# A change to a kernel

A Trainium2 kernel in raw Bass. Each change is traced through the code before it is run; then its result is given, and at the end why.

## The kernel

This version passes the check below. Parts that the changes do not touch are left out, as marked.

~~~python
from contextlib import ExitStack
import concourse.bass as bass
from concourse import mybir
F32 = mybir.dt.float32
BF16 = mybir.dt.bfloat16
F16 = mybir.dt.float16
U32 = mybir.dt.uint32
I32 = mybir.dt.int32
ALU = mybir.AluOpType
ACT = mybir.ActivationFunctionType
AX_X = mybir.AxisListType.X
P = 128
EPS = 1e-5
LOG_TINY = -87.33654
BIG = 4096.0
def xattn_moe_kernel(nc, x, ctx_in, Wq, bq, Wk, bk, Wv, bv, gate_w, gate_b, w1, b1, w2, b2, out):
    B, SQ, D = x.shape
    SKV = ctx_in.shape[1]
    E, _, H = w1.shape
    N = B * SQ
    I = SQ // P
    T = B * I
    S = E - 1
    J = S + T
    C = H // P
    SCALE = 1.0 / float(D) ** 0.5
    EXT = D + E
    ROW = EXT + 2
    RING = 8
    NB2 = E * D // P
    LOG_I, LOG_T, LOG_SQ = (n.bit_length() - 1 for n in (I, T, SQ))
    assert D == P and H == C * P and SKV <= P and B == 2 and E == 8 and T == S + 1
    assert (I, T, SQ) == (1 << LOG_I, 1 << LOG_T, 1 << LOG_SQ)
    rows_dram = nc.dram_tensor("token_rows", [N, ROW], F32).ap()
    b2_dram = nc.dram_tensor("b2_parts", [3, E * D], BF16).ap()
    with ExitStack() as ctx:
        def sb(name, shape, dt=F32):
            return ctx.enter_context(nc.sbuf_tensor(name, shape, dt))
        def sem(name):
            return ctx.enter_context(nc.semaphore(name))
        bank = [ctx.enter_context(nc.psum_tensor(f"bank{i}", [P, 512], F32)) for i in range(8)]
        x_sb = sb("x_sb", [P, B, I, EXT])
        ctx_sb = sb("ctx_sb", [SKV, B, D])
        wq_sb, wk_sb, wv_sb = sb("wq_sb", [P, D]), sb("wk_sb", [P, D]), sb("wv_sb", [P, D])
        bq_sb, bk_sb, bv_sb = sb("bq_sb", [P, 1]), sb("bk_sb", [P, 1]), sb("bv_sb", [1, D])
        bv_col = sb("bv_col", [P, 1])
        gw_sb, gb_sb = sb("gw_sb", [P, E]), sb("gb_sb", [P, E])
        w1_sb = sb("w1_sb", [P, S, H])
        w2_sb = sb("w2_sb", [P, S, C, D])
        b1_sb, b1T = sb("b1_sb", [E * C, P]), sb("b1T", [P, E, C])
        w1_more, w2_more = sb("w1_more", [P, T, H]), sb("w2_more", [P, T, C, D])
        b1_more, b2_more = sb("b1_more", [P, T, C]), sb("b2_more", [3, T, D], BF16)
        b2_sb = sb("b2_sb", [P, NB2])
        ident = sb("ident", [P, P])
        centre = sb("centre", [P, P])
        before = sb("before", [P, P], BF16)
        ones_bf = sb("ones_bf", [P, P], BF16)
# ... lines 58 to 73 left out
        stats, mv, varp, rstd = sb("stats", [P, T, 6]), sb("mv", [P, T, 2]), sb("varp", [P, T]), sb("rstd", [P, T])
        std = sb("std", [P, T])
        shift, mean_n = sb("shift", [P, T]), sb("mean_n", [P, T])
        xn, xT = sb("xn", [P, B, I, D]), sb("xT", [P, B, I, P])
        p_sb, pn_sb = sb("p_sb", [P, B, I, SKV]), sb("pn_sb", [P, B, I, SKV])
        smax, nsmax, ssum, sinv = (sb(n, [P, B, I]) for n in ("smax", "nsmax", "ssum", "sinv"))
        pT = sb("pT", [SKV, B, I, P])
# ... lines 81 to 103 left out
        emptyv = sb("emptyv", [P, J])
        row_int, part_p, part_b, part_i, part_pb = (sb(n, [P, J], I32) for n in ("row_int", "part_p", "part_b", "part_i", "part_pb"))
        part_ie = sb("part_ie", [P, J])
        part = sb("part", [P, 3, NB2], BF16)
        rest = sb("rest", [P, 2, NB2])
        b2_rows = sb("b2_rows", [3, E * D], BF16)
        gat = sb("gat", [P, J, ROW])
        xs, xsT = sb("xs", [P, 2, D]), sb("xsT", [P, 2, P])
        hT = sb("hT", [P, 2, C, P])
        y_sb = sb("y_sb", [P, J, D])
        x_loaded = [sem(f"x_loaded{b}") for b in range(B)]
        ctx_loaded, wq_loaded, wk_loaded, wv_loaded = (sem(n) for n in (
            "ctx_loaded", "wq_loaded", "wk_loaded", "wv_loaded"))
        bk_loaded, gate_loaded, experts_loaded, b1_loaded = (sem(n) for n in (
            "bk_loaded", "gate_loaded", "experts_loaded", "b1_loaded"))
        bq_loaded, gw_loaded, bv_col_loaded = sem("bq_loaded"), sem("gw_loaded"), sem("bv_col_loaded")
        b2_loaded, b2_stored, b2_ready = sem("b2_loaded"), sem("b2_stored"), sem("b2_ready")
        pool_chain, dve_chain = sem("pool_chain"), sem("dve_chain")
        ident_ready, consts_ready, centre_ready, ones_bf_ready, ones_row_ready, warm_ready = (sem(n) for n in (
            "ident_ready", "consts_ready", "centre_ready", "ones_bf_ready", "ones_row_ready", "warm_ready"))
# ... lines 124 to 128 left out
        act_xn_ready, dve_xn_ready, xT_ps, xT_ready = sem("act_xn_ready"), sem("dve_xn_ready"), sem("xT_ps"), sem("xT_ready")
        s_ps, max_ready, p_ready, pT_ps, pT_ready = (sem(n) for n in (
            "s_ps", "max_ready", "p_ready", "pT_ps", "pT_ready"))
        pn_ready, x1_ps, stats_ready = sem("pn_ready"), sem("x1_ps"), sem("stats_ready")
        xg_ready, x1_ready, zd_ready, ez_ready = (sem(n) for n in ("xg_ready", "x1_ready", "zd_ready", "ez_ready"))
        pick_ready, weight_ready, esum_ready = sem("pick_ready"), sem("weight_ready"), sem("esum_ready")
        lo_f_ready, away_ready, act_hot_ready = sem("lo_f_ready"), sem("away_ready"), sem("act_hot_ready")
        lo_ready, pool_hot_ready, means_ready = sem("lo_ready"), sem("pool_hot_ready"), sem("means_ready")
        chosen_ready, rank_ps, hot_ready, slot_ps = (sem(n) for n in (
            "chosen_ready", "rank_ps", "hot_ready", "slot_ps"))
        parts_ready, rows_ready, rows_stored = sem("parts_ready"), sem("rows_ready"), sem("rows_stored")
        src_ready, dst_ready, table_ready = sem("src_ready"), sem("dst_ready"), sem("table_ready")
        gathered = [sem(f"gathered{k}") for k in range(RING)]
        more_loaded = [sem(f"more_loaded{k}") for k in range(T)]
        late_stored = [sem(f"late_stored{j}") for j in range(T, J)]
        xs_ready, xsT_ps, xsT_ready, y_ps, y_ready, y_stored = (sem(n) for n in (
            "xs_ready", "xsT_ps", "xsT_ready", "y_ps", "y_ready", "y_stored"))
        act_h_ps, act_h_ready, dve_h_ps, dve_h_ready = (sem(n) for n in (
            "act_h_ps", "act_h_ready", "dve_h_ps", "dve_h_ready"))
        x_dram = x.rearrange("b (p i) d -> b p i d", i=I)
        rows_store = rows_dram.rearrange("(p t) c -> p t c", t=T)
        out_dram = out.rearrange("b s d -> (b s) d")
        s_bank, pT_bank, xT_bank = [bank[0], bank[1]], [bank[2], bank[3]], [bank[6], bank[7]]
        def s_tile(b, i, n=SKV + E):
            return s_bank[b][:, i * (SKV + E):i * (SKV + E) + n]
        def x1_tile(b, i):
            return bank[4 + 2 * b + i // 2][:, (i % 2) * EXT:(i % 2 + 1) * EXT]
        def w1_of(j, c):
            return (w1_sb[:, j] if j < S else w1_more[:, j - S])[:, c * P:(c + 1) * P]
        def w2_of(j, c):
            return w2_sb[:, j, c, :] if j < S else w2_more[:, j - S, c, :]
        def b1_of(j, c):
            return b1T[:, j + 1, c:c + 1] if j < S else b1_more[:, j - S, c:c + 1]
        def b2_of(j):
            return b2_rows[:, (j + 1) * D:(j + 2) * D] if j < S else b2_more[:, j - S, :]
        xsT_bank = [bank[6], bank[0]]
        act_h_bank, dve_h_bank = [bank[4], bank[2]], [bank[5], bank[3]]
        y_bank = [bank[7], bank[1]]
        HALF = C // 2
        ACT_XN = 1
        POOL_HOT, ACT_HOT = 3, 2
        WARM = [28, 9, 0, 14, 4, 2, 0, 50, 34, 34, 2]
        def is_a_tile(eng, tiles, j):
            return eng.If(tiles > j)
        block = ctx.enter_context(nc.Block())
        @block.sync
        def _(sp):
            sp.dma_start(x_sb[:, 0, :, 0:D], x_dram[0]).then_inc(x_loaded[0], 16)
            sp.dma_start(ctx_sb[:, :, :], ctx_in.rearrange("b s d -> s b d")).then_inc(ctx_loaded, 16)
            sp.dma_start(wq_sb[:, :], Wq).then_inc(wq_loaded, 16)
            sp.dma_start(x_sb[:, 1, :, 0:D], x_dram[1]).then_inc(x_loaded[1], 16)
            sp.dma_start(bq_sb[:, :], bq.rearrange("(d a) -> d a", a=1)).then_inc(bq_loaded, 16)
            sp.dma_start(wv_sb[:, :], Wv).then_inc(wv_loaded, 16)
            sp.dma_start(bv_col[:, :], bv.rearrange("(d a) -> d a", a=1)).then_inc(bv_col_loaded, 16)
            sp.dma_start(bv_sb[:, :], bv.rearrange("(a d) -> a d", a=1)).then_inc(wv_loaded, 16)
            sp.dma_start(gb_sb[:, :], gate_b.rearrange("(a e) -> a e", a=1).to_broadcast([P, E])).then_inc(gate_loaded, 16)
            sp.dma_start(b2_sb[:, :], b2.rearrange("e d -> (e d)").rearrange("(p f) -> p f", p=P)).then_inc(b2_loaded, 16)
            sp.dma_start(b1_sb[:, :], b1.rearrange("e (c q) -> (e c) q", q=P)).then_inc(b1_loaded, 16)
            for lo_e, hi_e in ((1, E // 2), (E // 2, E)):
                sp.dma_start(w1_sb[:, lo_e - 1:hi_e - 1], w1[lo_e:hi_e].rearrange("e d h -> d e h")).then_inc(experts_loaded, 16)
                for e in range(lo_e, hi_e):
                    sp.dma_start(w2_sb[:, e - 1], w2[e].rearrange("(c p) d -> p c d", p=P)).then_inc(experts_loaded, 16)
            sp.wait_ge(parts_ready, 1)
            sp.dma_start(b2_dram.rearrange("j (p f) -> p j f", p=P), part[:, :, :]).then_inc(b2_stored, 16)
            sp.wait_ge(b2_stored, 16)
            sp.dma_start(b2_rows[:, :], b2_dram).then_inc(b2_ready, 16)
            for b in range(B):
                sp.wait_ge(x1_ready, 2 * (b + 1))
                sp.dma_start(rows_store[:, b * I:(b + 1) * I, 0:EXT], rows[:, b, :, 0:EXT]).then_inc(rows_stored, 16)
            sp.wait_ge(means_ready, B)
            sp.wait_ge(rows_ready, 1)
            sp.dma_start(rows_store[:, :, EXT:], rows[:, :, :, EXT:].rearrange("p b i c -> p (b i) c")).then_inc(rows_stored, 16)
            sp.wait_ge(table_ready, 1)
            tiles = sp.value_load(table[0:1, T:T + 1], min_val=T, max_val=J)
            def fetch_weights(k):
                e = sp.value_load(table[0:1, k:k + 1], min_val=0, max_val=E - 1)
                here = more_loaded[k]
                sp.dma_start(w1_more[:, k, :], w1[bass.ds(e, 1)].rearrange("e d h -> d (e h)")).then_inc(here, 16)
                sp.dma_start(w2_more[:, k], w2[bass.ds(e, 1)].rearrange("e (c p) d -> p (e c) d", p=P)).then_inc(here, 16)
                sp.dma_start(b1_more[:, k, :], b1T[:, bass.ds(e, 1), :].rearrange("p e c -> p (e c)")).then_inc(here, 16)
                sp.dma_start(b2_more[:, k, :], b2_dram.rearrange("j (e d) -> j e d", e=E)[:, bass.ds(e, 1)]
                             .rearrange("j e d -> j (e d)")).then_inc(here, 16)
            sp.wait_ge(gathered[1], 16)
            fetch_weights(0)
            with ExitStack() as more:
                for j in range(T, J):
                    more.enter_context(sp.If(tiles > j))
                    fetch_weights(j - S)
            sp.wait_ge(y_stored, 16 * T)
            with ExitStack() as more:
                for j in range(T, J):
                    more.enter_context(sp.If(tiles > j))
                    sp.wait_ge(late_stored[j - T], 16)
        @block.gpsimd
        def _(pool):
            made = [0]
            def step(ins):
                made[0] += 1
                ins.then_inc(pool_chain, 1)
# ... lines 228 to 242 left out
            def inverse_root(src, dst, b, at):
                pool.wait_ge(var_ready, at)
                t = slice(b * I, (b + 1) * I)
                pool.tensor_tensor(dst[:, t], src[:, t], half[:, :], ALU.pow).then_inc(rstd_ready, 1)
# ... lines 247 to 257 left out
                last = pool.iota(at, pattern=pattern, base=base, channel_multiplier=scale,
                                 allow_small_or_imprecise_dtypes=True)
            last.then_inc(consts_ready, 1)
            pool.wait_ge(b2_loaded, 16)
            step(pool.tensor_copy(part[:, 0], b2_sb[:, :]))
            pool.wait_ge(pool_chain, made[0])
            step(pool.tensor_tensor(rest[:, 0], b2_sb[:, :], part[:, 0], ALU.subtract))
            pool.wait_ge(pool_chain, made[0])
            step(pool.tensor_copy(part[:, 1], rest[:, 0]))
            pool.wait_ge(pool_chain, made[0])
            step(pool.tensor_tensor(rest[:, 1], rest[:, 0], part[:, 1], ALU.subtract))
            pool.wait_ge(pool_chain, made[0])
            pool.tensor_copy(part[:, 2], rest[:, 1]).then_inc(parts_ready, 1)
            for b in range(B):
                inverse_root(varp2, rstd2, b, B + b + 1)
            pool.wait_ge(weight_ready, 1)
            step(pool.tensor_tensor(weighted[:, :], weight[:, :], rstd2[:, :], ALU.mult))
            pool.wait_ge(pool_chain, made[0])
            pool.wait_ge(esum_ready, 1)
            pool.tensor_tensor(rows[:, :, :, EXT + 1], weighted[:, :].rearrange("p (b i) -> p b i", b=B),
                               inv_esum[:, :].rearrange("p (b i) -> p b i", b=B), ALU.mult).then_inc(rows_ready, 1)
            pool.wait_ge(lo_ready, 1)
            for t in range(T - POOL_HOT, T):
                ins = pool.tensor_scalar(lo_hot[:, t, :], lo_iota[:, :], lo[:, t:t + 1], None, ALU.is_equal)
            ins.then_inc(pool_hot_ready, 1)
            def gather(j):
                pool.indirect_dma_start(gat[:, j, :], None, rows_dram,
                                        bass.IndirectOffsetOnAxis(src_row[:, j:j + 1], 0)).then_inc(gathered[j % RING], 16)
            def scatter(j):
                pool.wait_ge(y_ready, j + 1)
                pool.indirect_dma_start(out_dram, bass.IndirectOffsetOnAxis(dst_row[:, j:j + 1], 0), y_sb[:, j, :], None,
                                        bounds_check=N - 1, oob_is_err=False).then_inc(
                                            y_stored if j < T else late_stored[j - T], 16)
# ... lines 291 to 297 left out
            def gather_ahead(j):
                pool.wait_ge(gathered[j % RING], 16 * (j // RING))
                gather(j)
# ... lines 301 to 313 left out
        def _(act):
            act.wait_ge(warm_ready, 1)
            act.activation(warm[:, :], warm[:, :], ACT.Exp)
            act.dma_start(wk_sb[:, :], Wk).then_inc(wk_loaded, 16)
            act.dma_start(bk_sb[:, :], bk.rearrange("(d a) -> d a", a=1)).then_inc(bk_loaded, 16)
            act.dma_start(gw_sb[:, :], gate_w).then_inc(gw_loaded, 16)
            act.wait_ge(ctxT_ps, 1)
            act.copy(ctxT[:, :, :], bank[0][:, 0:B * SKV].rearrange("p (b s) -> p b s", b=B)).then_inc(ctxT_ready, 1)
            act.wait_ge(kT_ps, 1)
            act.wait_ge(bk_loaded, 16)
            act.activation(kT[:, :, :], bank[2][:, 0:B * SKV].rearrange("p (b s) -> p b s", b=B), ACT.Identity,
                           bias=bk_sb[:, 0:1]).then_inc(kT_ready, 1)
            def normalize(b):
                act.wait_ge(x_loaded[b], 16)
                act.wait_ge(shift_ready, b + 1)
                for i in range(ACT_XN):
                    t = b * I + i
                    act.activation(xn[:, b, i], x_sb[:, b, i, 0:D], ACT.Identity, bias=shift[:, t:t + 1],
                                   scale=rstd[:, t:t + 1]).then_inc(act_xn_ready, 1)
            normalize(0)
            act.wait_ge(xT_ps, 1)
            act.copy(xT[:, 0], xT_bank[0][:, :].rearrange("p (i q) -> p i q", i=I)).then_inc(xT_ready, 1)
            act.wait_ge(sw_ps, 1)
            act.copy(score_w[:, :, 0:SKV], bank[3][:, 0:B * SKV].rearrange("p (b s) -> p b s", b=B)).then_inc(
                score_w_ready, 1)
            act.wait_ge(vT_ps, 1)
            act.wait_ge(bv_col_loaded, 16)
            act.activation(vT[:, :, :], bank[2][:, 0:B * SKV].rearrange("p (b s) -> p b s", b=B), ACT.Identity,
                           bias=bv_col[:, 0:1]).then_inc(vT_ready, 1)
            normalize(1)
            def exp_scores(b):
                act.wait_ge(max_ready, b + 1)
                for i in range(I):
                    act.activation(p_sb[:, b, i], s_tile(b, i, SKV), ACT.Exp, bias=nsmax[:, b, i:i + 1], scale=SCALE,
                                   accum_out=ssum[:, b, i:i + 1]).then_inc(p_ready, 1)
            exp_scores(0)
            exp_scores(1)
            act.wait_ge(pT_ps, 2)
            act.wait_ge(pT_ready, 1)
            act.copy(pT[:, 1], pT_bank[1][0:SKV, :].rearrange("p (i q) -> p i q", i=I)).then_inc(pT_ready, 1)
            for k in range(2 * B):
                act.wait_ge(stats_ready, k + 1)
# ... lines 356 to 367 left out
            def copy_xsT(j):
                act.wait_ge(xsT_ps, j + 1)
                act.copy(xsT[:, j % 2], xsT_bank[j % 2][:, 0:P]).then_inc(xsT_ready, 1)
            def relu_half(j):
                if j >= S:
                    act.wait_ge(more_loaded[j - S], 64)
                act.wait_ge(act_h_ps, j + 1)
                for c in range(HALF):
                    act.activation(hT[:, j % 2, c], act_h_bank[j % 2][:, c * P:(c + 1) * P], ACT.Relu,
                                   bias=b1_of(j, c)).then_inc(act_h_ready, 1)
            act.wait_ge(table_ready, 1)
            tiles = act.value_load(table[0:1, T:T + 1], min_val=T, max_val=J)
            def step_and_next(j):
                if j + 1 < T:
                    copy_xsT(j + 1)
                    relu_half(j)
                elif j + 1 < J:
                    with act.If(tiles > j + 1):
                        copy_xsT(j + 1)
                        relu_half(j)
                        step_and_next(j + 1)
                    with act.Else():
                        relu_half(j)
                else:
                    relu_half(j)
# ... lines 393 to 396 left out
        def _(dve):
            made = [0]
            def step(ins):
                made[0] += 1
                ins.then_inc(dve_chain, 1)
                return made[0]
            def settled(at=None):
                dve.wait_ge(dve_chain, made[0] if at is None else at)
            def over_e(a, n=E):
                return a.unsqueeze(2).to_broadcast([a.shape[0], a.shape[1], n])
            def over_t(a, n=T):
                return a.unsqueeze(1).to_broadcast([a.shape[0], n, a.shape[1]])
            def variance(src, b, stats, mv, varp):
                for i in range(I):
                    last = step(dve.bn_stats(stats[:, b * I + i, :], src(i)))
                for i in range(I):
                    settled(last - I + 1 + i)
                    step(dve.bn_aggr(mv[:, b * I + i, :], stats[:, b * I + i, :]))
                settled()
                t = slice(b * I, (b + 1) * I)
                dve.tensor_scalar(varp[:, t], mv[:, t, 1], EPS, None, ALU.add).then_inc(var_ready, 1)
            def row_shift(b):
                ts = slice(b * I, (b + 1) * I)
                dve.wait_ge(rstd_ready, b + 1)
                step(dve.tensor_tensor(mean_n[:, ts], mv[:, ts, 0], rstd[:, ts], ALU.mult))
                settled()
                dve.tensor_scalar(shift[:, ts], mean_n[:, ts], -1.0, 1.0, ALU.mult, ALU.add).then_inc(shift_ready, 1)
            def normalize(t):
                dve.tensor_scalar(xn[:, t // I, t % I], x_sb[:, t // I, t % I, 0:D], rstd[:, t:t + 1], shift[:, t:t + 1],
                                  ALU.mult, ALU.add).then_inc(dve_xn_ready, 1)
            dve.memset(warm[:, :], 0.0).then_inc(warm_ready, 1)
            dve.wait_ge(x_loaded[0], 16)
            variance(lambda i: x_sb[:, 0, i, 0:D], 0, stats, mv, varp)
            row_shift(0)
            dve.wait_ge(shift_ready, 1)
            for t in range(ACT_XN, I):
# ... lines 433 to 435 left out
            settled()
            dve.wait_ge(wqT_ps, 1)
            dve.tensor_scalar(wqT[:, :], bank[1][:, 0:P], bq_share[:, 0:1], None, ALU.add).then_inc(wqT_ready, 1)
            dve.wait_ge(gwc_ps, 1)
            dve.tensor_copy(score_w[:, :, SKV:], over_t(bank[4][:, 0:E], B)).then_inc(gwc_ready, 1)
            dve.wait_ge(x_loaded[1], 16)
            variance(lambda i: x_sb[:, 1, i, 0:D], 1, stats, mv, varp)
            row_shift(1)
            dve.wait_ge(shift_ready, 2)
            for t in range(I + ACT_XN, T):
                normalize(t)
            step(dve.tensor_tensor(std[:, :], varp[:, :], rstd[:, :], ALU.mult))
            def row_max(b):
                dve.wait_ge(s_ps, b + 1)
                step(dve.tensor_reduce(smax[:, b], s_bank[b][:, 0:I * (SKV + E)].rearrange(
                    "p (i s) -> p i s", i=I)[:, :, 0:SKV], AX_X, ALU.max))
                settled()
                dve.tensor_scalar(nsmax[:, b], smax[:, b], -SCALE, None, ALU.mult).then_inc(max_ready, 1)
            def softmax(b):
                dve.wait_ge(p_ready, I * (b + 1))
                step(dve.reciprocal(sinv[:, b], ssum[:, b]))
                dve.tensor_tensor(x_sb[:, b, :, D:], s_bank[b][:, 0:I * (SKV + E)].rearrange(
                    "p (i s) -> p i s", i=I)[:, :, SKV:], over_e(std[:, b * I:(b + 1) * I]), ALU.mult).then_inc(xg_ready, 1)
                settled()
                dve.tensor_tensor(pn_sb[:, b], p_sb[:, b], over_e(sinv[:, b], SKV), ALU.mult).then_inc(pn_ready, 1)
            row_max(0)
            dve.wait_ge(xT_ps, 2)
            dve.wait_ge(xT_ready, 1)
            dve.tensor_copy(xT[:, 1], xT_bank[1][:, :].rearrange("p (i q) -> p i q", i=I)).then_inc(xT_ready, 1)
            dve.wait_ge(v_ps, 1)
            dve.tensor_copy(v_sb[:, :, :], bank[3][0:SKV, 0:B * EXT].rearrange("p (b d) -> p b d", b=B))
            dve.tensor_copy(b1T[:, :, :], bank[3][:, B * EXT:B * EXT + E * C].rearrange("p (e c) -> p e c", c=C)).then_inc(v_ready, 1)
            softmax(0)
            row_max(1)
            dve.wait_ge(pT_ps, 1)
            dve.tensor_copy(pT[:, 0], pT_bank[0][0:SKV, :].rearrange("p (i q) -> p i q", i=I)).then_inc(pT_ready, 1)
            softmax(1)
            for b in range(B):
                for i in range(I):
# ... lines 475 to 477 left out
                    if i % 2 == 1:
                        ins.then_inc(stats_ready, 1)
                for i in range(I):
                    t = b * I + i
# ... lines 482 to 485 left out
                ts = slice(b * I, (b + 1) * I)
                dve.tensor_scalar(varp2[:, ts], mv2[:, ts, 1], EPS, None, ALU.add).then_inc(var_ready, 1)
                dve.tensor_copy(rows[:, b, :, EXT], mv2[:, ts, 0]).then_inc(means_ready, 1)
            dve.wait_ge(gate_loaded, 16)
# ... lines 490 to 578 left out
            settled()
            dve.tensor_tensor(dst_row[:, :], part_pb[:, :], part_ie[:, :], ALU.add).then_inc(dst_ready, 1)
            def scale_rows(j):
                dve.wait_ge(gathered[j % RING], 16 * (j // RING + 1))
                dve.tensor_scalar(xs[:, j % 2], gat[:, j, 0:D], gat[:, j, EXT:EXT + 1], gat[:, j, EXT + 1:EXT + 2], ALU.subtract,
                                  ALU.mult).then_inc(xs_ready, 1)
            def relu_half(j):
                if j >= S:
                    dve.wait_ge(more_loaded[j - S], 64)
                dve.wait_ge(dve_h_ps, j + 1)
                for c in range(HALF, C):
                    dve.tensor_scalar(hT[:, j % 2, c], dve_h_bank[j % 2][:, (c - HALF) * P:(c - HALF + 1) * P],
                                      b1_of(j, c), 0.0, ALU.add, ALU.max).then_inc(dve_h_ready, 1)
            def add_residual(j):
                dve.wait_ge(y_ps, j + 1)
                dve.tensor_tensor(y_sb[:, j, :], y_bank[j % 2][:, 0:D], gat[:, j, 0:D], ALU.add).then_inc(y_ready, 1)
            def step_and_next(j):
                if j + 1 < T:
                    scale_rows(j + 1)
                    relu_half(j)
                    if j:
                        add_residual(j - 1)
                elif j + 1 < J:
                    with dve.If(tiles > j + 1):
                        scale_rows(j + 1)
                        relu_half(j)
                        add_residual(j - 1)
                        step_and_next(j + 1)
                    with dve.Else():
                        finish(j)
                else:
                    finish(j)
            def finish(j):
                relu_half(j)
                add_residual(j - 1)
                add_residual(j)
            dve.wait_ge(table_ready, 1)
            tiles = dve.value_load(table[0:1, T:T + 1], min_val=T, max_val=J)
            scale_rows(0)
            for j in range(T):
                step_and_next(j)
        @block.tensor
        def _(pe):
            def keep_warm(n, to):
                for _ in range(n):
                    pe.matmul(to[:, 0:P], ones_bf[:, :], ones_bf[:, :], start=True, stop=True)
            pe.wait_ge(ones_bf_ready, 1)
            keep_warm(WARM[0], bank[7])
            pe.wait_ge(ident_ready, 1)
            pe.wait_ge(ctx_loaded, 16)
            for b in range(B):
                ins = pe.transpose(bank[0][:, b * SKV:(b + 1) * SKV], ctx_sb[:, b, :], ident[0:SKV, 0:SKV])
            ins.then_inc(ctxT_ps, 1)
            keep_warm(WARM[1], bank[7])
            pe.wait_ge(wk_loaded, 16)
# ... lines 634 to 641 left out
            def transpose_x(b):
                for i in range(I):
                    if i < ACT_XN:
                        pe.wait_ge(act_xn_ready, b * ACT_XN + i + 1)
                    else:
                        pe.wait_ge(dve_xn_ready, b * (I - ACT_XN) + i - ACT_XN + 1)
                    ins = pe.transpose(xT_bank[b][:, i * P:(i + 1) * P], xn[:, b, i], ident[:, :])
                ins.then_inc(xT_ps, 1)
            keep_warm(WARM[10], bank[7])
            transpose_x(0)
            pe.wait_ge(kT_ready, 1)
            pe.wait_ge(wqT_ready, 1)
            pe.matmul(bank[3][:, 0:B * SKV], wqT[:, :], kT[:, :, :].rearrange("p b s -> p (b s)"),
                      start=True, stop=True).then_inc(sw_ps, 1)
            def scores(b):
                pe.wait_ge(xT_ready, b + 1)
                for i in range(I):
                    ins = pe.matmul(s_tile(b, i), xT[:, b, i], score_w[:, b], start=True, stop=True)
                ins.then_inc(s_ps, 1)
            pe.wait_ge(wv_loaded, 32)
            pe.matmul(bank[2][:, 0:B * SKV], wv_sb[:, :], ctxT_all, start=True, stop=True).then_inc(vT_ps, 1)
            pe.wait_ge(gwc_ready, 1)
            pe.wait_ge(score_w_ready, 1)
            scores(0)
            pe.wait_ge(ones_row_ready, 1)
            for b in range(B):
                o = bank[3][0:SKV, b * EXT:b * EXT + D]
                pe.matmul(o, ctxT[:, b, :], wv_sb[:, :], start=True, stop=False)
# ... lines 670 to 673 left out
            for b in range(B):
                ins = pe.matmul(bank[3][0:SKV, b * EXT + D:(b + 1) * EXT], vT[:, b, :], score_w[:, b, SKV:],
                                start=True, stop=True)
            ins.then_inc(v_ps, 1)
            transpose_x(1)
            keep_warm(WARM[3], bank[6])
            scores(1)
            def transpose_p(b):
                pe.wait_ge(pn_ready, b + 1)
                for i in range(I):
                    ins = pe.transpose(pT_bank[b][0:SKV, i * P:(i + 1) * P], pn_sb[:, b, i], ident[:, :])
                ins.then_inc(pT_ps, 1)
            def add_x(b):
                pe.wait_ge(xg_ready, b + 1)
                for i in range(I):
                    pe.matmul(x1_tile(b, i), ident[:, :], x_sb[:, b, i, :], start=i % 2 == 0, stop=False,
                              skip_group_check=True)
            def attend(b):
                pe.wait_ge(pT_ready, b + 1)
                for i in range(I):
                    ins = pe.matmul(x1_tile(b, i), pT[:, b, i], v_sb[:, b], start=False, stop=True, skip_group_check=True)
                    if i % 2 == 1:
                        ins.then_inc(x1_ps, 1)
            keep_warm(WARM[4], xT_bank[0])
            transpose_p(0)
            add_x(0)
            pe.wait_ge(v_ready, 1)
            attend(0)
            keep_warm(WARM[5], bank[6])
            transpose_p(1)
            add_x(1)
            attend(1)
            keep_warm(WARM[7], bank[2])
            pe.wait_ge(consts_ready, 1)
# ... lines 708 to 715 left out
            pe.matmul(rank, before[:, :], chosen[:, :, :].rearrange("p t e -> p (t e)"), start=False, stop=True,
                      skip_group_check=True).then_inc(rank_ps, 1)
            keep_warm(WARM[8], bank[0])
            pe.wait_ge(hot_ready, 1)
            pe.wait_ge(pool_hot_ready, 1)
            pe.wait_ge(act_hot_ready, ACT_HOT)
            for t in range(T):
                ins = pe.matmul(bank[3][:, 0:2 * J], lo_hot[:, t, :], hit[:, t].rearrange("p a j -> p (a j)"),
                                start=t == 0, stop=t == T - 1)
            ins.then_inc(slot_ps, 1)
            def turn_x(j):
                pe.wait_ge(xs_ready, j + 1)
                pe.transpose(xsT_bank[j % 2][:, 0:P], xs[:, j % 2], ident[:, :]).then_inc(xsT_ps, 1)
            def layer1(j):
                if j >= S:
                    pe.wait_ge(more_loaded[j - S], 64)
                pe.wait_ge(xsT_ready, j + 1)
                for c in range(C):
                    to, at, done = ((act_h_bank, c, act_h_ps) if c < HALF else (dve_h_bank, c - HALF, dve_h_ps))
                    ins = pe.matmul(to[j % 2][:, at * P:(at + 1) * P], w1_of(j, c), xsT[:, j % 2], start=True, stop=True)
                    if c in (HALF - 1, C - 1):
                        ins.then_inc(done, 1)
            def layer2(j):
                if j >= 2:
                    pe.wait_ge(y_ready, j - 1)
                for c in range(C):
                    if c < HALF:
                        pe.wait_ge(act_h_ready, HALF * j + c + 1)
                    else:
                        pe.wait_ge(dve_h_ready, (C - HALF) * j + c - HALF + 1)
                    pe.matmul(y_bank[j % 2][:, 0:D], hT[:, j % 2, c], w2_of(j, c), start=c == 0, stop=False)
                pe.matmul(y_bank[j % 2][:, 0:D], ones_bf[0:3, :], b2_of(j), start=False, stop=True).then_inc(y_ps, 1)
            def step_and_next(j):
                layer1(j)
                if j + 1 < T:
                    turn_x(j + 1)
                    if j:
                        layer2(j - 1)
                elif j + 1 < J:
                    with pe.If(tiles > j + 1):
                        turn_x(j + 1)
                        layer2(j - 1)
                        step_and_next(j + 1)
                    with pe.Else():
                        layer2(j - 1)
                        layer2(j)
                else:
                    layer2(j - 1)
                    layer2(j)
            pe.wait_ge(b2_ready, 16)
            pe.wait_ge(experts_loaded, 16 * (2 + S))
            pe.wait_ge(table_ready, 1)
            tiles = pe.value_load(table[0:1, T:T + 1], min_val=T, max_val=J)
# ... lines 769 to 772 left out
_INS = ['x', 'ctx_1024', 'L0_xattn_Wq', 'L0_xattn_bq', 'L0_xattn_Wk', 'L0_xattn_bk', 'L0_xattn_Wv', 'L0_xattn_bv',
        'L0_ffn_gate_w', 'L0_ffn_gate_b', 'L0_ffn_w1', 'L0_ffn_b1', 'L0_ffn_w2', 'L0_ffn_b2']
def kernel(**inputs):
# ... lines 776 to 781 left out
    for name in _INS:
        a = _np.ascontiguousarray(inputs[name])
        arrays[f"in_{name}"] = a
        args.append(nc.dram_tensor(f"in_{name}", a.shape, _mybir.dt.from_np(a.dtype), kind="ExternalInput").ap())
    shape = inputs['x'].shape
    args.append(nc.dram_tensor("out_0", shape, _mybir.dt.float32, kind="ExternalOutput").ap())
# ... lines 788 to 791 left out
~~~

## The check

Each version is built for the chip and then run in the instruction-level simulator with its race detector on. The run must end, and the outputs must be finite and agree with the reference within bounds. A version can fail by a data race, a semaphore race, a deadlock, NaN or inf, wrong values, a read of memory that it has not written, or a refusal by the build. The simulator fills memory that was never written with NaN and refuses most reads of bytes that still belong to an earlier tile. The race detector takes semaphore waits and drains, with what follows from them, as order. Queue order serves between TensorE's matmuls and transposes, except in the row-tile case below; on another engine it does not order a compute instruction's write after an earlier compute instruction's read, whatever the distance. It also counts as data races, when nothing orders them, two engines on one PSUM bank and 32-partition quadrant, reads included; two matmuls from different row tiles of one tiling mode into one bank and quadrant; and two Pool instructions in which different Q7 cores both read or both write the same 16 partitions, the cores being counted from each operand's start partition. A wait on an engine's compute instruction covers its earlier compute instructions. Most reads of SBUF or PSUM bytes last written under another tensor's name are refused, padding included.

## Change 1, to the kernel above

~~~diff
--- before.py
+++ after.py
@@ -27,12 +27,10 @@
     EXT = D + E
     ROW = EXT + 2
     RING = 8
-    NB2 = E * D // P
     LOG_I, LOG_T, LOG_SQ = (n.bit_length() - 1 for n in (I, T, SQ))
     assert D == P and H == C * P and SKV <= P and B == 2 and E == 8 and T == S + 1
     assert (I, T, SQ) == (1 << LOG_I, 1 << LOG_T, 1 << LOG_SQ)
     rows_dram = nc.dram_tensor("token_rows", [N, ROW], F32).ap()
-    b2_dram = nc.dram_tensor("b2_parts", [3, E * D], BF16).ap()
     with ExitStack() as ctx:
         def sb(name, shape, dt=F32):
             return ctx.enter_context(nc.sbuf_tensor(name, shape, dt))
@@ -49,8 +47,7 @@
         w2_sb = sb("w2_sb", [P, S, C, D])
         b1_sb, b1T = sb("b1_sb", [E * C, P]), sb("b1T", [P, E, C])
         w1_more, w2_more = sb("w1_more", [P, T, H]), sb("w2_more", [P, T, C, D])
-        b1_more, b2_more = sb("b1_more", [P, T, C]), sb("b2_more", [3, T, D], BF16)
-        b2_sb = sb("b2_sb", [P, NB2])
+        b1_more, b2_more = sb("b1_more", [P, T, C]), sb("b2_more", [P, T, D])
         ident = sb("ident", [P, P])
         centre = sb("centre", [P, P])
         before = sb("before", [P, P], BF16)
@@ -104,12 +101,11 @@
         emptyv = sb("emptyv", [P, J])
         row_int, part_p, part_b, part_i, part_pb = (sb(n, [P, J], I32) for n in ("row_int", "part_p", "part_b", "part_i", "part_pb"))
         part_ie = sb("part_ie", [P, J])
-        part = sb("part", [P, 3, NB2], BF16)
-        rest = sb("rest", [P, 2, NB2])
-        b2_rows = sb("b2_rows", [3, E * D], BF16)
+        b2_wide = sb("b2_wide", [P, S, D])
         gat = sb("gat", [P, J, ROW])
         xs, xsT = sb("xs", [P, 2, D]), sb("xsT", [P, 2, P])
         hT = sb("hT", [P, 2, C, P])
+        xb2 = sb("xb2", [P, 2, D])
         y_sb = sb("y_sb", [P, J, D])
         x_loaded = [sem(f"x_loaded{b}") for b in range(B)]
         ctx_loaded, wq_loaded, wk_loaded, wv_loaded = (sem(n) for n in (
@@ -117,7 +113,7 @@
         bk_loaded, gate_loaded, experts_loaded, b1_loaded = (sem(n) for n in (
             "bk_loaded", "gate_loaded", "experts_loaded", "b1_loaded"))
         bq_loaded, gw_loaded, bv_col_loaded = sem("bq_loaded"), sem("gw_loaded"), sem("bv_col_loaded")
-        b2_loaded, b2_stored, b2_ready = sem("b2_loaded"), sem("b2_stored"), sem("b2_ready")
+        b2_loaded = sem("b2_loaded")
         pool_chain, dve_chain = sem("pool_chain"), sem("dve_chain")
         ident_ready, consts_ready, centre_ready, ones_bf_ready, ones_row_ready, warm_ready = (sem(n) for n in (
             "ident_ready", "consts_ready", "centre_ready", "ones_bf_ready", "ones_row_ready", "warm_ready"))
@@ -136,13 +132,14 @@
         lo_ready, pool_hot_ready, means_ready = sem("lo_ready"), sem("pool_hot_ready"), sem("means_ready")
         chosen_ready, rank_ps, hot_ready, slot_ps = (sem(n) for n in (
             "chosen_ready", "rank_ps", "hot_ready", "slot_ps"))
-        parts_ready, rows_ready, rows_stored = sem("parts_ready"), sem("rows_ready"), sem("rows_stored")
+        rows_ready, rows_stored = sem("rows_ready"), sem("rows_stored")
         src_ready, dst_ready, table_ready = sem("src_ready"), sem("dst_ready"), sem("table_ready")
         gathered = [sem(f"gathered{k}") for k in range(RING)]
         more_loaded = [sem(f"more_loaded{k}") for k in range(T)]
         late_stored = [sem(f"late_stored{j}") for j in range(T, J)]
         xs_ready, xsT_ps, xsT_ready, y_ps, y_ready, y_stored = (sem(n) for n in (
             "xs_ready", "xsT_ps", "xsT_ready", "y_ps", "y_ready", "y_stored"))
+        xb2_ready = sem("xb2_ready")
         act_h_ps, act_h_ready, dve_h_ps, dve_h_ready = (sem(n) for n in (
             "act_h_ps", "act_h_ready", "dve_h_ps", "dve_h_ready"))
         x_dram = x.rearrange("b (p i) d -> b p i d", i=I)
@@ -160,38 +157,34 @@
         def b1_of(j, c):
             return b1T[:, j + 1, c:c + 1] if j < S else b1_more[:, j - S, c:c + 1]
         def b2_of(j):
-            return b2_rows[:, (j + 1) * D:(j + 2) * D] if j < S else b2_more[:, j - S, :]
+            return b2_wide[:, j, :] if j < S else b2_more[:, j - S, :]
         xsT_bank = [bank[6], bank[0]]
         act_h_bank, dve_h_bank = [bank[4], bank[2]], [bank[5], bank[3]]
         y_bank = [bank[7], bank[1]]
         HALF = C // 2
         ACT_XN = 1
         POOL_HOT, ACT_HOT = 3, 2
-        WARM = [28, 9, 0, 14, 4, 2, 0, 50, 34, 34, 2]
+        WARM = [28, 9, 0, 0, 8, 8, 0, 50, 34, 34, 2]
         def is_a_tile(eng, tiles, j):
             return eng.If(tiles > j)
         block = ctx.enter_context(nc.Block())
         @block.sync
         def _(sp):
             sp.dma_start(x_sb[:, 0, :, 0:D], x_dram[0]).then_inc(x_loaded[0], 16)
-            sp.dma_start(ctx_sb[:, :, :], ctx_in.rearrange("b s d -> s b d")).then_inc(ctx_loaded, 16)
-            sp.dma_start(wq_sb[:, :], Wq).then_inc(wq_loaded, 16)
             sp.dma_start(x_sb[:, 1, :, 0:D], x_dram[1]).then_inc(x_loaded[1], 16)
+            sp.dma_start(bk_sb[:, :], bk.rearrange("(d a) -> d a", a=1)).then_inc(bk_loaded, 16)
             sp.dma_start(bq_sb[:, :], bq.rearrange("(d a) -> d a", a=1)).then_inc(bq_loaded, 16)
-            sp.dma_start(wv_sb[:, :], Wv).then_inc(wv_loaded, 16)
+            sp.dma_start(gw_sb[:, :], gate_w).then_inc(gw_loaded, 16)
             sp.dma_start(bv_col[:, :], bv.rearrange("(d a) -> d a", a=1)).then_inc(bv_col_loaded, 16)
             sp.dma_start(bv_sb[:, :], bv.rearrange("(a d) -> a d", a=1)).then_inc(wv_loaded, 16)
             sp.dma_start(gb_sb[:, :], gate_b.rearrange("(a e) -> a e", a=1).to_broadcast([P, E])).then_inc(gate_loaded, 16)
-            sp.dma_start(b2_sb[:, :], b2.rearrange("e d -> (e d)").rearrange("(p f) -> p f", p=P)).then_inc(b2_loaded, 16)
             sp.dma_start(b1_sb[:, :], b1.rearrange("e (c q) -> (e c) q", q=P)).then_inc(b1_loaded, 16)
             for lo_e, hi_e in ((1, E // 2), (E // 2, E)):
                 sp.dma_start(w1_sb[:, lo_e - 1:hi_e - 1], w1[lo_e:hi_e].rearrange("e d h -> d e h")).then_inc(experts_loaded, 16)
                 for e in range(lo_e, hi_e):
                     sp.dma_start(w2_sb[:, e - 1], w2[e].rearrange("(c p) d -> p c d", p=P)).then_inc(experts_loaded, 16)
-            sp.wait_ge(parts_ready, 1)
-            sp.dma_start(b2_dram.rearrange("j (p f) -> p j f", p=P), part[:, :, :]).then_inc(b2_stored, 16)
-            sp.wait_ge(b2_stored, 16)
-            sp.dma_start(b2_rows[:, :], b2_dram).then_inc(b2_ready, 16)
+            sp.dma_start(b2_wide[:, :, :], b2[1:].rearrange("e d -> (e d)").rearrange("(a f) -> a f", a=1)
+                         .to_broadcast([P, S * D])).then_inc(b2_loaded, 16)
             for b in range(B):
                 sp.wait_ge(x1_ready, 2 * (b + 1))
                 sp.dma_start(rows_store[:, b * I:(b + 1) * I, 0:EXT], rows[:, b, :, 0:EXT]).then_inc(rows_stored, 16)
@@ -206,8 +199,7 @@
                 sp.dma_start(w1_more[:, k, :], w1[bass.ds(e, 1)].rearrange("e d h -> d (e h)")).then_inc(here, 16)
                 sp.dma_start(w2_more[:, k], w2[bass.ds(e, 1)].rearrange("e (c p) d -> p (e c) d", p=P)).then_inc(here, 16)
                 sp.dma_start(b1_more[:, k, :], b1T[:, bass.ds(e, 1), :].rearrange("p e c -> p (e c)")).then_inc(here, 16)
-                sp.dma_start(b2_more[:, k, :], b2_dram.rearrange("j (e d) -> j e d", e=E)[:, bass.ds(e, 1)]
-                             .rearrange("j e d -> j (e d)")).then_inc(here, 16)
+                sp.dma_start(b2_more[:, k, :], b2[bass.ds(e, 1)].to_broadcast([P, D])).then_inc(here, 16)
             sp.wait_ge(gathered[1], 16)
             fetch_weights(0)
             with ExitStack() as more:
@@ -258,16 +250,6 @@
                 last = pool.iota(at, pattern=pattern, base=base, channel_multiplier=scale,
                                  allow_small_or_imprecise_dtypes=True)
             last.then_inc(consts_ready, 1)
-            pool.wait_ge(b2_loaded, 16)
-            step(pool.tensor_copy(part[:, 0], b2_sb[:, :]))
-            pool.wait_ge(pool_chain, made[0])
-            step(pool.tensor_tensor(rest[:, 0], b2_sb[:, :], part[:, 0], ALU.subtract))
-            pool.wait_ge(pool_chain, made[0])
-            step(pool.tensor_copy(part[:, 1], rest[:, 0]))
-            pool.wait_ge(pool_chain, made[0])
-            step(pool.tensor_tensor(rest[:, 1], rest[:, 0], part[:, 1], ALU.subtract))
-            pool.wait_ge(pool_chain, made[0])
-            pool.tensor_copy(part[:, 2], rest[:, 1]).then_inc(parts_ready, 1)
             for b in range(B):
                 inverse_root(varp2, rstd2, b, B + b + 1)
             pool.wait_ge(weight_ready, 1)
@@ -314,9 +296,10 @@
         def _(act):
             act.wait_ge(warm_ready, 1)
             act.activation(warm[:, :], warm[:, :], ACT.Exp)
+            act.dma_start(ctx_sb[:, :, :], ctx_in.rearrange("b s d -> s b d")).then_inc(ctx_loaded, 16)
             act.dma_start(wk_sb[:, :], Wk).then_inc(wk_loaded, 16)
-            act.dma_start(bk_sb[:, :], bk.rearrange("(d a) -> d a", a=1)).then_inc(bk_loaded, 16)
-            act.dma_start(gw_sb[:, :], gate_w).then_inc(gw_loaded, 16)
+            act.dma_start(wq_sb[:, :], Wq).then_inc(wq_loaded, 16)
+            act.dma_start(wv_sb[:, :], Wv).then_inc(wv_loaded, 16)
             act.wait_ge(ctxT_ps, 1)
             act.copy(ctxT[:, :, :], bank[0][:, 0:B * SKV].rearrange("p (b s) -> p b s", b=B)).then_inc(ctxT_ready, 1)
             act.wait_ge(kT_ps, 1)
@@ -336,11 +319,13 @@
             act.wait_ge(sw_ps, 1)
             act.copy(score_w[:, :, 0:SKV], bank[3][:, 0:B * SKV].rearrange("p (b s) -> p b s", b=B)).then_inc(
                 score_w_ready, 1)
+            normalize(1)
             act.wait_ge(vT_ps, 1)
             act.wait_ge(bv_col_loaded, 16)
             act.activation(vT[:, :, :], bank[2][:, 0:B * SKV].rearrange("p (b s) -> p b s", b=B), ACT.Identity,
                            bias=bv_col[:, 0:1]).then_inc(vT_ready, 1)
-            normalize(1)
+            act.wait_ge(xT_ps, 2)
+            act.copy(xT[:, 1], xT_bank[1][:, :].rearrange("p (i q) -> p i q", i=I)).then_inc(xT_ready, 1)
             def exp_scores(b):
                 act.wait_ge(max_ready, b + 1)
                 for i in range(I):
@@ -348,8 +333,9 @@
                                    accum_out=ssum[:, b, i:i + 1]).then_inc(p_ready, 1)
             exp_scores(0)
             exp_scores(1)
+            act.wait_ge(pT_ps, 1)
+            act.copy(pT[:, 0], pT_bank[0][0:SKV, :].rearrange("p (i q) -> p i q", i=I)).then_inc(pT_ready, 1)
             act.wait_ge(pT_ps, 2)
-            act.wait_ge(pT_ready, 1)
             act.copy(pT[:, 1], pT_bank[1][0:SKV, :].rearrange("p (i q) -> p i q", i=I)).then_inc(pT_ready, 1)
             for k in range(2 * B):
                 act.wait_ge(stats_ready, k + 1)
@@ -425,8 +411,9 @@
                 dve.tensor_scalar(xn[:, t // I, t % I], x_sb[:, t // I, t % I, 0:D], rstd[:, t:t + 1], shift[:, t:t + 1],
                                   ALU.mult, ALU.add).then_inc(dve_xn_ready, 1)
             dve.memset(warm[:, :], 0.0).then_inc(warm_ready, 1)
-            dve.wait_ge(x_loaded[0], 16)
-            variance(lambda i: x_sb[:, 0, i, 0:D], 0, stats, mv, varp)
+            for b in range(B):
+                dve.wait_ge(x_loaded[b], 16)
+                variance(lambda i: x_sb[:, b, i, 0:D], b, stats, mv, varp)
             row_shift(0)
             dve.wait_ge(shift_ready, 1)
             for t in range(ACT_XN, I):
@@ -436,39 +423,33 @@
             settled()
             dve.wait_ge(wqT_ps, 1)
             dve.tensor_scalar(wqT[:, :], bank[1][:, 0:P], bq_share[:, 0:1], None, ALU.add).then_inc(wqT_ready, 1)
+            row_shift(1)
             dve.wait_ge(gwc_ps, 1)
             dve.tensor_copy(score_w[:, :, SKV:], over_t(bank[4][:, 0:E], B)).then_inc(gwc_ready, 1)
-            dve.wait_ge(x_loaded[1], 16)
-            variance(lambda i: x_sb[:, 1, i, 0:D], 1, stats, mv, varp)
-            row_shift(1)
+            std_at = step(dve.tensor_tensor(std[:, :], varp[:, :], rstd[:, :], ALU.mult))
             dve.wait_ge(shift_ready, 2)
             for t in range(I + ACT_XN, T):
                 normalize(t)
-            step(dve.tensor_tensor(std[:, :], varp[:, :], rstd[:, :], ALU.mult))
             def row_max(b):
                 dve.wait_ge(s_ps, b + 1)
                 step(dve.tensor_reduce(smax[:, b], s_bank[b][:, 0:I * (SKV + E)].rearrange(
                     "p (i s) -> p i s", i=I)[:, :, 0:SKV], AX_X, ALU.max))
+                settled(std_at)
+                dve.tensor_tensor(x_sb[:, b, :, D:], s_bank[b][:, 0:I * (SKV + E)].rearrange(
+                    "p (i s) -> p i s", i=I)[:, :, SKV:], over_e(std[:, b * I:(b + 1) * I]), ALU.mult).then_inc(xg_ready, 1)
                 settled()
                 dve.tensor_scalar(nsmax[:, b], smax[:, b], -SCALE, None, ALU.mult).then_inc(max_ready, 1)
             def softmax(b):
                 dve.wait_ge(p_ready, I * (b + 1))
                 step(dve.reciprocal(sinv[:, b], ssum[:, b]))
-                dve.tensor_tensor(x_sb[:, b, :, D:], s_bank[b][:, 0:I * (SKV + E)].rearrange(
-                    "p (i s) -> p i s", i=I)[:, :, SKV:], over_e(std[:, b * I:(b + 1) * I]), ALU.mult).then_inc(xg_ready, 1)
                 settled()
                 dve.tensor_tensor(pn_sb[:, b], p_sb[:, b], over_e(sinv[:, b], SKV), ALU.mult).then_inc(pn_ready, 1)
             row_max(0)
-            dve.wait_ge(xT_ps, 2)
-            dve.wait_ge(xT_ready, 1)
-            dve.tensor_copy(xT[:, 1], xT_bank[1][:, :].rearrange("p (i q) -> p i q", i=I)).then_inc(xT_ready, 1)
+            row_max(1)
             dve.wait_ge(v_ps, 1)
             dve.tensor_copy(v_sb[:, :, :], bank[3][0:SKV, 0:B * EXT].rearrange("p (b d) -> p b d", b=B))
             dve.tensor_copy(b1T[:, :, :], bank[3][:, B * EXT:B * EXT + E * C].rearrange("p (e c) -> p e c", c=C)).then_inc(v_ready, 1)
             softmax(0)
-            row_max(1)
-            dve.wait_ge(pT_ps, 1)
-            dve.tensor_copy(pT[:, 0], pT_bank[0][0:SKV, :].rearrange("p (i q) -> p i q", i=I)).then_inc(pT_ready, 1)
             softmax(1)
             for b in range(B):
                 for i in range(I):
@@ -589,9 +570,15 @@
                 for c in range(HALF, C):
                     dve.tensor_scalar(hT[:, j % 2, c], dve_h_bank[j % 2][:, (c - HALF) * P:(c - HALF + 1) * P],
                                       b1_of(j, c), 0.0, ALU.add, ALU.max).then_inc(dve_h_ready, 1)
+                add_b2(j)
+            def add_b2(j):
+                if j >= 2:
+                    dve.wait_ge(y_ready, j - 1)
+                dve.tensor_tensor(xb2[:, j % 2], gat[:, j, 0:D], b2_of(j), ALU.add).then_inc(xb2_ready, 1)
             def add_residual(j):
+                dve.wait_ge(xb2_ready, j + 1)
                 dve.wait_ge(y_ps, j + 1)
-                dve.tensor_tensor(y_sb[:, j, :], y_bank[j % 2][:, 0:D], gat[:, j, 0:D], ALU.add).then_inc(y_ready, 1)
+                dve.tensor_tensor(y_sb[:, j, :], y_bank[j % 2][:, 0:D], xb2[:, j % 2], ALU.add).then_inc(y_ready, 1)
             def step_and_next(j):
                 if j + 1 < T:
                     scale_rows(j + 1)
@@ -612,6 +599,7 @@
                 relu_half(j)
                 add_residual(j - 1)
                 add_residual(j)
+            dve.wait_ge(b2_loaded, 16)
             dve.wait_ge(table_ready, 1)
             tiles = dve.value_load(table[0:1, T:T + 1], min_val=T, max_val=J)
             scale_rows(0)
@@ -662,7 +650,9 @@
             pe.matmul(bank[2][:, 0:B * SKV], wv_sb[:, :], ctxT_all, start=True, stop=True).then_inc(vT_ps, 1)
             pe.wait_ge(gwc_ready, 1)
             pe.wait_ge(score_w_ready, 1)
+            transpose_x(1)
             scores(0)
+            scores(1)
             pe.wait_ge(ones_row_ready, 1)
             for b in range(B):
                 o = bank[3][0:SKV, b * EXT:b * EXT + D]
@@ -675,9 +665,6 @@
                 ins = pe.matmul(bank[3][0:SKV, b * EXT + D:(b + 1) * EXT], vT[:, b, :], score_w[:, b, SKV:],
                                 start=True, stop=True)
             ins.then_inc(v_ps, 1)
-            transpose_x(1)
-            keep_warm(WARM[3], bank[6])
-            scores(1)
             def transpose_p(b):
                 pe.wait_ge(pn_ready, b + 1)
                 for i in range(I):
@@ -694,14 +681,14 @@
                     ins = pe.matmul(x1_tile(b, i), pT[:, b, i], v_sb[:, b], start=False, stop=True, skip_group_check=True)
                     if i % 2 == 1:
                         ins.then_inc(x1_ps, 1)
-            keep_warm(WARM[4], xT_bank[0])
+            add_x(0)
+            add_x(1)
+            keep_warm(WARM[4], bank[2])
             transpose_p(0)
-            add_x(0)
+            keep_warm(WARM[5], bank[0])
+            transpose_p(1)
             pe.wait_ge(v_ready, 1)
             attend(0)
-            keep_warm(WARM[5], bank[6])
-            transpose_p(1)
-            add_x(1)
             attend(1)
             keep_warm(WARM[7], bank[2])
             pe.wait_ge(consts_ready, 1)
@@ -726,7 +713,7 @@
             def turn_x(j):
                 pe.wait_ge(xs_ready, j + 1)
                 pe.transpose(xsT_bank[j % 2][:, 0:P], xs[:, j % 2], ident[:, :]).then_inc(xsT_ps, 1)
-            def layer1(j):
+            def layer1(j, turn_next=True):
                 if j >= S:
                     pe.wait_ge(more_loaded[j - S], 64)
                 pe.wait_ge(xsT_ready, j + 1)
@@ -735,6 +722,8 @@
                     ins = pe.matmul(to[j % 2][:, at * P:(at + 1) * P], w1_of(j, c), xsT[:, j % 2], start=True, stop=True)
                     if c in (HALF - 1, C - 1):
                         ins.then_inc(done, 1)
+                    if c == HALF - 1 and turn_next:
+                        turn_x(j + 1)
             def layer2(j):
                 if j >= 2:
                     pe.wait_ge(y_ready, j - 1)
@@ -743,26 +732,26 @@
                         pe.wait_ge(act_h_ready, HALF * j + c + 1)
                     else:
                         pe.wait_ge(dve_h_ready, (C - HALF) * j + c - HALF + 1)
-                    pe.matmul(y_bank[j % 2][:, 0:D], hT[:, j % 2, c], w2_of(j, c), start=c == 0, stop=False)
-                pe.matmul(y_bank[j % 2][:, 0:D], ones_bf[0:3, :], b2_of(j), start=False, stop=True).then_inc(y_ps, 1)
+                    ins = pe.matmul(y_bank[j % 2][:, 0:D], hT[:, j % 2, c], w2_of(j, c), start=c == 0, stop=c == C - 1)
+                ins.then_inc(y_ps, 1)
             def step_and_next(j):
-                layer1(j)
                 if j + 1 < T:
-                    turn_x(j + 1)
+                    layer1(j)
                     if j:
                         layer2(j - 1)
                 elif j + 1 < J:
                     with pe.If(tiles > j + 1):
-                        turn_x(j + 1)
+                        layer1(j)
                         layer2(j - 1)
                         step_and_next(j + 1)
                     with pe.Else():
+                        layer1(j, turn_next=False)
                         layer2(j - 1)
                         layer2(j)
                 else:
+                    layer1(j, turn_next=False)
                     layer2(j - 1)
                     layer2(j)
-            pe.wait_ge(b2_ready, 16)
             pe.wait_ge(experts_loaded, 16 * (2 + S))
             pe.wait_ge(table_ready, 1)
             tiles = pe.value_load(table[0:1, T:T + 1], min_val=T, max_val=J)
~~~

### Trace

1. Hunks in order.
 - Setup: `NB2`, `b2_dram`, `b2_sb`, `part`, `rest` and `b2_rows` go. `b2_more` becomes fp32 `[P, T, D]`. `b2_wide [P, S, D]`, `xb2 [P, 2, D]` and `xb2_ready` are new.
 - `WARM` entries 3, 4 and 5 change.
 - SP/ACT: loads swap queues, the `b2_wide` broadcast load is new, and `fetch_weights` broadcasts a b2 row.
 - Pool: the bf16 split is removed.
 - ACT: `normalize(1)` moves earlier, and ACT takes both xT and both pT copies.
 - DVE: both variances come first, `row_shift(1)` moves earlier, `std_at` is new, and the xg product moves into `row_max`. `add_b2` is new.
 - PE: `transpose_x(1)`, `scores(1)`, `add_x` and `transpose_p` are reordered, and warm banks are 2 and 0. `turn_x` moves inside `layer1`, and the b2 matmul is dropped.

2. Space. Added: 3584 (`b2_wide`) + 2048 (`b2_more` growth) + 1024 (`xb2`) bytes. Removed: 2048 + 32 + 48 + 64. Net growth is 4464 bytes per partition. H is not printed, so no total can be formed. `HALF * P` columns in one bank bound C at 8, so the four weight tensors take at most 30 * 1024 * 4 = 122880 bytes, far under the roughly 208 KiB usable.

3. Are the DMA semaphores still exact? `wv_loaded` gets 16 from ACT and 16 from SP, and PE waits for 32, the total. `bk_loaded`, `gw_loaded`, `ctx_loaded` and `wq_loaded` have one load each. `experts_loaded` is 2 + 7 = 9 loads, and the wait is 16 * 9. `more_loaded[k]` still has four loads, 64. None can be met by a partial mixture.

4. Is the `b2_wide` load sound? The destination `b2_wide[:, :, :]` is [128, 7, 128]; the source after `.to_broadcast([P, S * D])` is [128, 896]. Element counts agree and flat order is e then d. Every other printed `dma_start` has equal shapes on both sides, such as the `"p b i c -> p (b i) c"` rearrangement. Whether the builder demands equal shapes is not shown, and the Trainium skill does not say. This remains a doubt, not a finding. A repeated source is legal for DMA; the destination names each byte once.

5. `b2_more[:, k, :]` from `b2[bass.ds(e, 1)].to_broadcast([P, D])` is [128, 128] on both sides, with a source row [1, 128]. The dynamic slice form is the one used on `w1`. `b2_of(j)` for j < 7 reads `b2_wide[:, j]`, which is `b2[1:][j]`, expert j + 1, the same as `b1T[:, j + 1]`.

6. Start of DVE. Variances 0 and 1 raise `var_ready` to 1 and 2. The lambda is called while `b` holds its value. Can `row_shift(1)`, waiting `rstd_ready` 2, hang? Its producer is Pool after `var_ready` 2, already issued. Pool lines around the first roots are left out; nothing printed ties them to later DVE work. `std` reads `varp` and `rstd` after `rstd_ready` 2, and that Pool work waited on `var_ready` 2, so `varp` is ordered too.

7. PE after vT: it waits `gwc_ready` and `score_w_ready`, then runs `transpose_x(1)`. That needs `act_xn_ready` 2 and `dve_xn_ready` up to 6. ACT reaches `normalize(1)` right after `score_w`; DVE normalizes tiles 5 to 7 before `row_max(0)`. ACT then does vT (vT_ps already issued), waits `xT_ps` 2 and copies. `scores(1)` waits `xT_ready` 2. No cycle. `xT_ready` and `pT_ready` now come from ACT alone.

8. `row_max(b)`: does the xg read of `s_bank[b]` collide with ACT's exp? ACT waits `max_ready` b + 1, set by `nsmax`, issued after the xg product. A wait on an engine's compute instruction covers its earlier compute instructions. `settled(std_at)` waits for the std step, and the later `settled()` covers smax. `row_max(1)` reads bank 1 while exp 0 reads bank 0: separate banks.

9. `add_x(0)` writes banks 4 and 5. The gwc read of bank 4 is closed by `gwc_ready`. `add_x(1)` writes 6 and 7; both xT reads are closed by `xT_ready` 2 in `scores(1)`. x's own columns are ordered through DVE's `x_loaded` waits and `xg_ready`. For accumulation, i = 0 starts a bank and i = 1 finds clear bits and overwrites. No later start touches 4 to 7 before `attend`, since warm matmuls use banks 2 and 0, so `attend` accumulates.

10. `keep_warm(WARM[4], bank[2])`: ACT's vT read of bank 2 precedes the xT copy whose `xT_ready` 2 PE has waited for. `keep_warm(WARM[5], bank[0])` follows `transpose_p(0)`, which waits `pn_ready` 1. DVE got there after `p_ready` 4, so exp 0 and the bank 0 reads are over.

11. `transpose_p(1)` now precedes `pe.wait_ge(v_ready, 1)` and overwrites bank 3, which DVE copies into `v_sb` and `b1T`. Its wait for `pn_ready` 2 names softmax(1), issued after both copies; that closes it. ACT's wait for `pT_ps` 1 needs softmax(0), which needs `p_ready` 4 and `v_ps`; both come before. `attend` waits `v_ready` and `pT_ready`.

12. Removed Pool block: its waits were `b2_loaded` and four on `pool_chain`. Did they order `lo_iota` for Pool's `lo_hot`? The later `weighted` step and its `pool_chain` wait still come between. PE loses `b2_ready` along with its only consumer.

13. `add_b2(j)`: j = 0 and 1 do not wait. At j = 2 it waits `y_ready` 1, set by `add_residual(0)` in step 1. At j = 7 it waits 6, from `add_residual(5)` in step 6. At j = 14 it waits 13, from residual 12 in step 13. So the `xb2` slot reuse is ordered, and `add_residual` waits `xb2_ready` j + 1. `gat[:, j]` was waited for in `scale_rows(j)`; `b2_more` through `more_loaded` 64; `b2_wide` through `b2_loaded` 16. The residual takes one PSUM and one SBUF input, legal for VectorE.

14. `turn_x(j + 1)` inside `layer1(j)` waits `xs_ready` j + 2. DVE issues `scale_rows(j + 1)` before `relu_half(j)`, after residual j - 2, whose `y_ps` comes from `layer2(j - 2)`, already issued by PE. At j = 0 no residual is involved. The `xsT` slot for j + 1 was last read by `layer1(j - 1)`, earlier on PE. The bank's ACT read was covered by `xsT_ready` j.

15. Tail: at j = 7, `tiles > 8` runs `layer1(7)` with `turn_x(8)`, matching the ACT and DVE branches. The Else branch passes `turn_next=False`; j = 14 also does. `y_ps` rises on c = C - 1 with stop set, once per tile. Left-out PE lines presumably start tile 0; they are unchanged.

16. Weighing. No race, cycle or value error appears in the printed lines. The riskiest moved access is `transpose_p(1)` into bank 3, closed by `pe.wait_ge(pn_ready, b + 1)`. The remaining doubt is a build refusal over the [128, 7, 128] against [128, 896] load. The forecast is a pass.

Verdict before the run: it passes the check (chance of passing: 77 in 100).

### Result

The version passed the check.

## Why change 1 passed

A near version failed with a data race:

~~~text
RaceCondition: Single-core race (core 0)
READ(std) without proper synchronization with prior op WRITE(std) which is DVE instruction #33, but this READ is only synchronized with DVE instructions through #32.
Prior Instruction I-859 : DVE TensorTensor out=[dt.float32@std_set:[[8, 128], [1, 8]]] in=[dt.float32@varp_set:[[8, 128], [1, 8]], dt.float32@rstd_set:[[8, 128], [1, 8]]] op=AluOpType.mult  update:S[dve_chain]++1
Current Instruction I-862 : DVE TensorTensor out=[dt.float32@x_sb_set+128:[[1088, 128], [136, 4], [1, 8]]] in=[dt.float32@bank0_set+77:[[512, 128], [85, 4], [1, 8]], dt.float32@std_set:[[8, 128], [1, 4], [0, 8]]] op=AluOpType.mult  update:S[xg_ready]++1
~~~

From that version to this one:

~~~diff
--- before.py
+++ after.py
@@ -427,12 +427,13 @@
             dve.wait_ge(gwc_ps, 1)
             dve.tensor_copy(score_w[:, :, SKV:], over_t(bank[4][:, 0:E], B)).then_inc(gwc_ready, 1)
+            std_at = step(dve.tensor_tensor(std[:, :], varp[:, :], rstd[:, :], ALU.mult))
             dve.wait_ge(shift_ready, 2)
             for t in range(I + ACT_XN, T):
                 normalize(t)
-            step(dve.tensor_tensor(std[:, :], varp[:, :], rstd[:, :], ALU.mult))
             def row_max(b):
                 dve.wait_ge(s_ps, b + 1)
                 step(dve.tensor_reduce(smax[:, b], s_bank[b][:, 0:I * (SKV + E)].rearrange(
                     "p (i s) -> p i s", i=I)[:, :, 0:SKV], AX_X, ALU.max))
+                settled(std_at)
                 dve.tensor_tensor(x_sb[:, b, :, D:], s_bank[b][:, 0:I * (SKV + E)].rearrange(
                     "p (i s) -> p i s", i=I)[:, :, SKV:], over_e(std[:, b * I:(b + 1) * I]), ALU.mult).then_inc(xg_ready, 1)
@@ -572,4 +573,6 @@
                 add_b2(j)
             def add_b2(j):
+                if j >= 2:
+                    dve.wait_ge(y_ready, j - 1)
                 dve.tensor_tensor(xb2[:, j % 2], gat[:, j, 0:D], b2_of(j), ALU.add).then_inc(xb2_ready, 1)
             def add_residual(j):
~~~

The easiest break is the first xg product. The change moves it out of `softmax(b)` into `row_max(b)`, ahead of that function's bare `settled()`. It reads `std`, which DVE itself wrote a little earlier.

In the kernel before the change, `row_max(0)` ran its `settled()` before `softmax(0)`. That wait on `dve_chain` covered the `std` step. After the move, that `settled()` comes too late for the product, and the new `settled(std_at)` takes its place.

The near version lacks that line and has the `std` step after the normalize loop. It also lacks the `y_ready` wait in `add_b2`, which this message does not concern. Its message names the pair: WRITE(std) is I-859, DVE instruction #33, and READ(std) is I-862, ordered only through #32. I-862 reads `bank0` and 4 columns of `std`, so it is the product of `row_max(0)`.

This version saves the step's count as `std_at` and waits for it before the product. The earlier position of the `std` step also gives an order by the printed lines: PE's `transpose_x(1)` waits for the last normalize before `scores(0)` raises `s_ps`, so the `s_ps` wait in `row_max(0)` covers DVE through that normalize. In the near version `std` came just after it, which fits #32 and #33. Either edit should suffice alone (neither was run alone).

The deciding rule is the message's: a read must be synchronized with the write, even on one engine. The Trainium skill's VectorE page agrees that the DRAIN does not make a same-engine read-after-write safe. It also says one intervening DVE op removed the stale read, and the `tensor_reduce` stands between, so the near version's effect on a chip is open (not run).

The trace in hindsight. The forecast was right. Step 8 decided it with "`settled(std_at)` waits for the std step", though briefly: it did not say that the moved product had lost the cover of the `settled()` in `row_max`. The last step named `transpose_p(1)` into bank 3 as the riskiest access; its closing line holds, but the near version's run broke at `std`.

The result settles step 4's doubt: the builder accepts the [128, 7, 128] destination with the [128, 896] source. Step 2's net growth of 4464 bytes recounts, and the build had room.

Step 15 rested on left-out lines with "presumably start tile 0", and step 6 partly on left-out Pool lines. The pass agrees with both in the simulator.

To carry over. When a DVE read is moved ahead of a semaphore wait in its helper, check which of its operands that wait covered, including those written on the same engine, and that a wait or an explicit drain that covers each write still stands before the read.
